# A change to a kernel

A Trainium2 kernel in raw Bass. Each change is traced through the code before it is run; then its result is given, and at the end why.

## The inputs

From the reference program:

~~~python
kernel_name = 'mk_hybrid_d1_jaxref_r4_1b2991'
~~~

The reference program's inputs, by name, type and shape:

~~~text
L0_attn_a_x: float32 [2, 1024, 1024]
L0_attn_a_w_attn: float32 [3072, 1024]
L0_attn_a_w_proj: float32 [1024, 1024]
L0_attn_a_adapter_wte: float32 [10, 1024]
L0_attn_a_gating: float32 [1]
L0_attn_b_Wqk_w: float32 [256, 1024]
L0_attn_b_Wqk_b: float32 [256]
L0_attn_b_Wv_w: float32 [128, 1024]
L0_attn_b_Wv_b: float32 [128]
L0_attn_b_Wo_w: float32 [1024, 128]
L0_attn_b_Wo_b: float32 [1024]
L0_ffn_W_base: float32 [1024, 1024]
L0_ffn_b_base: float32 [1024]
L0_ffn_W_router: float32 [8, 1024]
L0_ffn_b_router: float32 [8]
L0_ffn_lora_A: float32 [8, 1024, 16]
L0_ffn_lora_B: float32 [8, 16, 1024]
~~~

## The kernel

This version passes the check below. Parts that the changes do not touch are left out, as marked.

~~~python
from contextlib import ExitStack
import concourse.bass as bass
from concourse import mybir
F32 = mybir.dt.float32
F32R = mybir.dt.float32r
BF16 = mybir.dt.bfloat16
ALU = mybir.AluOpType
ACT = mybir.ActivationFunctionType
AX = mybir.AxisListType
P = 128
B = 2
T = 1024
C = 1024
TT = T // P
CC = C // P
HALF = 512
NH, HD = 32, 32
G = NH * HD // P
AK = 10
NE, R = 8, 16
NHB, HDB = 8, 16
GB = NHB // 4
EPS = 1e-5
MASKED = -1e30
SCALE_A = HD ** -0.5
SCALE_ADAPTER = C ** -0.5
SCALE_B_OUT = (NHB * HDB) ** -0.5
LAG = 3
RING = 4
AH = 3
PHASES = 11
PRODUCTS = ((0, 0), (0, 1), (1, 0))
class Heads:
    def __init__(self, causal):
        halves = [(t, h) for t in range(TT) for h in range(2)]
        if causal:
            self.main = [(t, max(t * P, h * HALF), (h + 1) * HALF) for t, h in halves if t * P < (h + 1) * HALF]
            self.max = [(t, h * HALF, min((h + 1) * HALF, (t + 1) * P), t if h == 0 else 4 + t)
                        for t, h in halves if h * HALF < (t + 1) * P]
        else:
            self.main = [(t, h * HALF, (h + 1) * HALF) for t, h in halves]
            self.max = [(t, h * HALF, (h + 1) * HALF, t + TT * h) for t, h in halves]
        self.causal = causal
        self.n = len(self.main)
        self.items = self.n + 1
        self.slots = 4 * self.n
        self.groups = G if causal else GB
        self.heads = 4 * self.groups
        self.pair = 1 if causal else 2
        self.lead = self.n + 6
        self.scale = SCALE_A if causal else 1.0
        self.last = [max(i for i, c in enumerate(self.main) if c[1] // HALF == h) for h in range(2)]
HA, HB = Heads(True), Heads(False)
def build_program(nc, x_in, w_qkv, w_proj, adapter, gating, rope_cos, rope_sin, w_base, b_base, w_lora_in,
                  b_router, w_lora_out, wb_qkv, bb_qkv, wb_out, bb_out, out):
    with ExitStack() as ctx:
# ... lines 57 to 68 left out
            def split(self, name, shape):
                return [self(f"{name}_{s}", shape, F32R) for s in ("hi", "lo")]
        def sem(name):
            return ctx.enter_context(nc.semaphore(name))
        def scratch(name, shape):
            return nc.dram_tensor(name, shape, F32, kind="Internal").ap()
        def raw(ap):
            return ap.bitcast(F32)
# ... lines 77 to 87 left out
        X = dense("X", [P, TT, C], F32)
# ... lines 89 to 103 left out
        at = early.split("at", [P, CC, AK])
# ... lines 105 to 120 left out
        att = Region(keep.at)
# ... lines 122 to 125 left out
        qst = att("qst", [98, 4, T], F32R)
        kst = att("kst", [98, 4, T], F32R)
        prob = att("prob", [P, 3, HALF], F32)
        phl = att.split("prob", [P, 2, HALF])
        vst = att("vst", [P, TT, 4, 96], F32R)
        src = [att.split(f"src{p}", [P, T]) for p in "qk"]
        turn = att("turn", [P, T], F32)
        rot = att("rot", [P, T], F32)
        vt = att("vt", [P, T], F32)
        y = att("y", [P, T], F32)
        den = att("den", [P, T], F32)
        rden = att("rden", [P, T], F32)
        y_tmp = att("y_tmp", [32, HALF], F32)
        ak_cur = att("ak_cur", [P, 2, 4 * AK], F32R)
        m_part = att("m_part", [P, 2, 16], F32)
# ... lines 141 to 146 left out
        banks = ctx.enter_context(nc.psum_tensor("banks", [P, 8, HALF], F32))
        AUX = banks[:, 0:2, :].rearrange("p b n -> p (b n)")
# ... lines 149 to 165 left out
        LN_DVE = 8
# ... lines 167 to 182 left out
        SA, SB = AttentionSems("a_"), AttentionSems("b_")
# ... lines 184 to 186 left out
        den_in, r_done, rd_out, rden_in = sem("den_in"), sem("r_done"), sem("rd_out"), sem("rden_in")
        y_mul, yt_out = sem("y_mul"), sem("yt_out")
# ... lines 189 to 201 left out
        SD, SO = DenseSems("d_", 4), DenseSems("o_", 1)
# ... lines 203 to 207 left out
        F_DVE = 14
        out_st = sem("out_st")
        def settle(eng):
            eng.sem_inc(passed, 1)
# ... lines 212 to 275 left out
        def pe_norm(pe, b, n):
            i = 4 * b + n
            for t in range(TT):
# ... lines 279 to 281 left out
                for c in range(CC):
                    last = pe.transpose(norm_bank(t)[:, c, :], xn[:, t % 2, c * P:(c + 1) * P], ident[:])
                last.then_inc(ln_tr, 1)
        def main_bank(k):
            return banks[:, 4 + k % 2, :]
        def max_bank(i):
            return banks[:, 2 + i % 2, :]
        def pe_max(pe, H, S, b, g, v, first=False, last=False):
            j, i = divmod(v, H.n)
            if last and v > H.slots:
                return
            if i == 0 and not (first and v == 0):
                n = H.items * (j - 1) + H.n
                pe.wait_ge(S.m_ready, H.heads * b + 4 * g + j)
                pe.wait_ge(S.max_used, H.items * (H.heads * b + 4 * g) + n - 1)
                pe.transpose(max_bank(n)[0:TT, 0:P], m_part[:, (j - 1) % 2, 0:TT], ident[:]).then_inc(S.max_ready, 1)
            if last and j >= 4:
                return
            n = H.items * j + i
            if i == 0:
                pe.wait_ge(S.stk_in[j % 4], 96 * (H.groups * b + g + j // 4 + 1))
            if not (first and n < 2):
                pe.wait_ge(S.max_used, H.items * (H.heads * b + 4 * g) + n - 1)
            qt, k0, k1, _ = H.max[i]
            diag = H.causal and k1 == (qt + 1) * P
# ... lines 307 to 312 left out
            mm.then_inc(S.max_ready, 1)
        def dve_max(dve, H, S, b, g, v, first=False, last=False):
            j, i = divmod(v, H.n)
            hb = H.heads * b + 4 * g
            if last and v > H.slots:
                return
            if i == 0 and not (first and v == 0):
                n, h = H.items * (j - 1) + H.n, j - 1
                dve.wait_ge(S.max_ready, H.items * hb + n + 1)
                if not (first and h < 2):
                    dve.wait_ge(S.aug_in[h % 2], 32 * (H.heads // 2 * b + 2 * g + h // 2))
                bank = max_bank(n)[0:TT, 0:P]
                dve.tensor_scalar(m_row[0][:, h % 2, :], bank, -1.0, None, ALU.mult).then_inc(S.mh_done, 1)
                dve.wait_ge(S.mh_done, hb + h + 1)
                dve.scalar_tensor_tensor(out=m_row[1][:, h % 2, :], in0=bank, scalar=-1.0,
                                         in1=raw(m_row[0][:, h % 2, :]), op0=ALU.mult,
                                         op1=ALU.subtract).then_inc(S.max_used, 1)
            if last and j >= 4:
                return
            n = H.items * j + i
            _, k0, k1, col = H.max[i]
            dve.wait_ge(S.max_ready, H.items * hb + n + 1)
            dve.tensor_reduce(m_part[:, j % 2, col:col + 1], max_bank(n)[:, 0:k1 - k0], AX.X,
                              ALU.max).then_inc(S.max_used, 1)
            if i == H.n - 1:
                lo, n2 = (4, 4) if H.causal else (0, TT)
                dve.wait_ge(S.max_used, H.items * hb + n + 1)
                dve.tensor_tensor(m_part[:, j % 2, lo:lo + n2], m_part[:, j % 2, lo:lo + n2],
                                  m_part[:, j % 2, 8:8 + n2], ALU.max).then_inc(S.m_ready, 1)
        def sp_max_rows(sp, H, S, b, g, h):
            sp.wait_ge(S.max_used, H.items * (H.heads * b + 4 * g + h + 1))
            settle(sp)
            for s in range(2):
                sp.dma_start(raw(qst[96 + s:97 + s, h % 4, :]), raw(m_row[s][:, h % 2, :])).then_inc(S.aug_in[h % 2], 16)
        def sp_stack(sp, H, S, b, g, h, first=False):
            width = HD if H.causal else HDB
            at_row = h * width if H.causal else (4 * g + h) * width
            rows = slice(at_row, at_row + width)
            if H.causal:
                sp.wait_ge(S.src_lo, 2 * H.groups * b + 2 * g + 2)
            else:
                sp.wait_ge(S.src_lo, 2 * b + 2)
            if not first:
                settle(sp)
                sp.wait_ge(S.pv_done, H.slots * (H.groups * b + g - 1) + H.n * (h + 1))
            settle(sp)
            for stack, part, order in ((qst, 0, (0, 1, 0)), (kst, 1, (0, 0, 1))):
                for i, s in enumerate(order):
                    sp.dma_start(raw(stack[32 * i:32 * i + width, h, :]),
                                 raw(src[part][s][rows, :])).then_inc(S.stk_in[h], 16)
        def pe_scores(pe, H, S, b, g, k, first=False):
            j, c = divmod(k, H.n)
            u = H.slots * (H.groups * b + g) + k
            if c == 0:
                pe.wait_ge(S.aug_in[j % 2], 32 * (H.heads // 2 * b + 2 * g + j // 2 + 1))
            if not (first and k < 2):
                pe.wait_ge(S.exp_done, u - 1)
            kt, q0, q1 = H.main[c]
            diag = H.causal and q0 == kt * P
            bank = main_bank(k)
            mm = pe.matmul(bank[:, 0:q1 - q0], kst[:, j % 4, kt * P:(kt + 1) * P], qst[:, j % 4, q0:q1],
                           start=True, stop=True)
            if diag:
                mm = pe.matmul(bank[:, 0:P], ident16[:], mask_main[:], start=False, stop=True, skip_group_check=True)
            mm.then_inc(S.st_ready, 1)
        def act_exp(act, H, S, b, g, k, ring, first=False):
            kt, q0, q1 = H.main[k % H.n]
            u = H.slots * (H.groups * b + g) + k
            act.wait_ge(S.st_ready, u + 1)
            if not (first and k < 3):
                act.wait_ge(S.lo_done, u - 2)
            act.activation(prob[:, (ring + k) % 3, 0:q1 - q0], main_bank(k)[:, 0:q1 - q0], ACT.Exp,
                           scale=H.scale).then_inc(S.exp_done, 1)
        def act_hi(act, H, S, b, g, k, ring, first=False):
            kt, q0, q1 = H.main[k % H.n]
            u = H.slots * (H.groups * b + g) + k
            act.wait_ge(S.exp_done, u + 1)
            if not (first and k < 2):
                act.wait_ge(S.pv_done, u - 1)
            act.copy(phl[0][:, k % 2, 0:q1 - q0], prob[:, (ring + k) % 3, 0:q1 - q0]).then_inc(S.hi_done, 1)
        def dve_lo(dve, H, S, b, g, k, ring):
            kt, q0, q1 = H.main[k % H.n]
            u = H.slots * (H.groups * b + g) + k
            dve.wait_ge(S.hi_done, u + 1)
            dve.tensor_tensor(phl[1][:, k % 2, 0:q1 - q0], prob[:, (ring + k) % 3, 0:q1 - q0],
                              raw(phl[0][:, k % 2, 0:q1 - q0]), ALU.subtract).then_inc(S.lo_done, 1)
        def pe_pv(pe, H, S, b, g, k, first=False):
            if k < 0:
                g, k = g - 1, k + H.slots
            j, c = divmod(k, H.n)
            kt, q0, q1 = H.main[c]
            half = q0 // HALF
            u = H.slots * (H.groups * b + g) + k
            pe.wait_ge(S.lo_done, u + 1)
            if H.causal:
                v_stat = vst[:, kt, j, :]
                if k == 0:
                    pe.wait_ge(S.v_lo, H.groups * b + g + 1)
            else:
                v_stat = vsb[:, kt, 4 * g + j, :]
            if kt == 0 and j % H.pair == 0 and not (first and j == 0):
                pe.wait_ge(S.y_done, 2 * ((H.heads * b + 4 * g + j) // H.pair if not H.causal else H.heads * b + 4 * g + j)
                           - 1 + half)
            for s in range(2):
                mm = pe.matmul(banks[0:96, 6 + half, q0 - half * HALF:q1 - half * HALF], v_stat,
                               phl[s][:, k % 2, 0:q1 - q0], start=(kt == 0 and s == 0 and j % H.pair == 0),
                               stop=True,
                               skip_group_check=True)
            mm.then_inc(S.pv_done, 1)
        def y_index(H, b, g, j, half):
            per = H.heads // H.pair
            return 2 * (per * b + 4 // H.pair * g + j // H.pair) + half
        def act_y(act, H, S, b, g, j, half, first=False):
            n = y_index(H, b, g, j, half)
            act.wait_ge(S.pv_done, H.slots * (H.groups * b + g) + H.n * j + H.last[half] + 1)
            if not (first and j // H.pair == 0 and half == 0):
                act.wait_ge(S.y_done, n)
            row = 32 * (j % 4) if H.causal else 32 * ((4 * g + j) // 2)
            act.copy(y_tmp[:], banks[32:64, 6 + half, :])
            act.copy(den[row:row + 32, half * HALF:(half + 1) * HALF], banks[64:96, 6 + half, :]).then_inc(S.y_tmp, 1)
        def dve_y(dve, H, S, b, g, j, half):
            n = y_index(H, b, g, j, half)
            dve.wait_ge(S.y_tmp, n + 1)
            row = 32 * (j % 4) if H.causal else 32 * ((4 * g + j) // 2)
            dve.tensor_tensor(y[row:row + 32, half * HALF:(half + 1) * HALF], banks[0:32, 6 + half, :], y_tmp[:],
                              ALU.add).then_inc(S.y_done, 1)
# ... lines 439 to 442 left out
                        yield (AUX[:, h * HALF:(h + 1) * HALF], wq[part][a][:, c, :],
                               xt[x][:, c, h * HALF:(h + 1) * HALF], c == 0 and (a, x) == (0, 0),
                               c == CC - 1 and (a, x) == PRODUCTS[-1])
        Q_SLOTS, K_SLOTS, V_SLOTS = range(2, 10), range(10, 18), range(20, 28)
        PER_SLOT = 6
        def pe_a_part(pe, b, g, p):
            pe.wait_ge(SA.w_lo, 3 * G * b + 3 * g + p + 1)
            if p == 0:
                pe.wait_ge(SA.v_lo, G * b + g)
            else:
                pe.wait_ge(SA.raw_in, 2 * G * b + 2 * g + p)
        def pe_a_adapter(pe, b, g):
            pe.wait_ge(ak_in, G * b + g + 1)
            pe.wait_ge(SA.src_lo, 2 * G * b + 2 * g + 1)
            pe.wait_ge(a_vt_in, G * b + g + 1)
            for h in range(2):
                for n, (a, x) in enumerate(PRODUCTS):
                    mm = pe.matmul(AUX[0:4 * AK, h * HALF:(h + 1) * HALF], ak_cur[:, a, :],
                                   src[0][x][:, h * HALF:(h + 1) * HALF], start=n == 0, stop=n == 2)
            mm.then_inc(asc_ready, 1)
        def dve_a_adapter_keys(dve, b, g, first=False):
            dve.wait_ge(asc_ready, G * b + g)
            dve.tensor_copy(ak_cur[:], raw(ak_all[:, g, :, :])).then_inc(ak_in, 1)
        def pe_a_values(pe, b, g):
            pe.wait_ge(asc_in, G * b + g + 1)
            for t in range(TT):
                mm = pe.transpose(AUX[:, t * P:(t + 1) * P], vt[:, t * P:(t + 1) * P], ident[:])
            mm.then_inc(SA.aux, 1)
        def turned_values():
            return AUX.rearrange("p (t j d) -> p t j d", t=TT, d=HD)
        def act_a_values(act, b, g):
            act.wait_ge(SA.aux, G * b + g + 1)
            act.wait_ge(SA.pv_done, HA.slots * (G * b + g))
            act.copy(vst[:, :, :, 0:HD], turned_values()).then_inc(SA.v_hi, 1)
        def dve_a_values(dve, b, g):
            dve.wait_ge(SA.v_hi, G * b + g + 1)
            dve.tensor_tensor(vst[:, :, :, HD:2 * HD], turned_values(), raw(vst[:, :, :, 0:HD]),
                              ALU.subtract).then_inc(SA.v_lo, 1)
        def act_a_copy_out(act, b, g, p):
            if p < 3:
                act.wait_ge(SA.proj_done, 3 * G * b + 3 * g + p + 1)
            else:
                act.wait_ge(asc_ready, G * b + g + 1)
            if p == 2:
                act.copy(vt[:], AUX).then_inc(a_vt_in, 1)
                return
            if p == 0:
                act.wait_ge(asc_out, 16 * (G * b + g))
# ... lines 491 to 497 left out
        def act_a_rope_hi(act, b, g, p):
            act.wait_ge(rope_done, 2 * G * b + 2 * g + p + 1)
            act.wait_ge(SA.stk_in[3], 96 * (G * b + g))
            act.copy(src[p][0][:], turn[:]).then_inc(SA.src_hi, 1)
        def dve_a_rope(dve, b, g, p):
            n = 2 * G * b + 2 * g + p
            dve.wait_ge(SA.raw_in, n + 1)
            dve.wait_ge(rope_done, n)
            settle(dve)
            dve.stream_shuffle(rot[:], turn[:], [(i + HD // 2) % HD for i in range(HD)]).then_inc(turned, 1)
            dve.wait_ge(turned, n + 1)
            dve.tensor_tensor(rot[:], rot[:], sin[:], ALU.mult).then_inc(sin_done, 1)
        def pool_a_rope(pool, b, g, p):
            n = 2 * G * b + 2 * g + p
            pool.wait_ge(turned, n + 1)
            pool.tensor_tensor(turn[:], turn[:], cos[:], ALU.mult).then_inc(cos_done, 1)
            pool.wait_ge(cos_done, n + 1)
            pool.wait_ge(sin_done, n + 1)
            pool.tensor_tensor(turn[:], turn[:], rot[:], ALU.add).then_inc(rope_done, 1)
            pool.wait_ge(SA.src_hi, n + 1)
            pool.tensor_tensor(src[p][1][:], turn[:], raw(src[p][0][:]), ALU.subtract).then_inc(SA.src_lo, 1)
        def sp_a_weights(sp, b, g, p):
            n = 3 * G * b + 3 * g + p
            sp.wait_ge(SA.w_lo, n)
            settle(sp)
            sp.dma_start(wq_raw[:], w_qkv[g, p]).then_inc(SA.w_in, 16)
        def pool_a_weights(pool, b, g, p, first=False):
# ... lines 525 to 547 left out
        def dve_a_result_reciprocals(dve, b, g):
            n = G * b + g
            dve.wait_ge(den_in, 16 * n + 16)
            dve.wait_ge(rd_out, 16 * n)
            dve.reciprocal(r_col[:], d_col[:]).then_inc(r_done, 1)
        def pool_a_result(pool, b, g):
            n = G * b + g
            pool.wait_ge(rden_in, 64 * n + 64)
            pool.tensor_tensor(rden[:], y[:], rden[:], ALU.mult).then_inc(y_mul, 1)
# ... lines 557 to 565 left out
        def pe_a_group(pe, b, g, first, more):
# ... lines 567 to 569 left out
            for k in range(HA.slots):
                if k + 1 < HA.slots or more:
                    pe_scores(pe, HA, SA, b, g, k + 1)
                if k == 0:
                    pe_a_values(pe, b, g)
                pe_max(pe, HA, SA, b, g, k + HA.lead, last=not more)
                for slots, p, products in parts:
                    if k not in slots:
                        continue
                    if k == slots[0]:
                        pe_a_part(pe, b, g + 1, p)
                    for _ in range(PER_SLOT):
                        o, a, x, start, stop = next(products)
                        mm = pe.matmul(o, a, x, start=start, stop=stop)
                    if k == slots[-1]:
                        mm.then_inc(SA.proj_done, 1)
                if k == 34 and more:
                    pe_a_adapter(pe, b, g + 1)
                if k > 0 or not first:
                    pe_pv(pe, HA, SA, b, g, k - 1, first)
        def act_a_group(act, b, g, first, more):
            for k in range(HA.slots):
                if k + 1 < HA.slots or more:
                    act_exp(act, HA, SA, b, g, k + 1, 0, first)
                act_hi(act, HA, SA, b, g, k, 0, first)
                if k == 0:
                    act_a_values(act, b, g)
                j, c = divmod(k, HA.n)
                if c == 10:
                    if j == 0 and not first:
                        act.wait_ge(den_in, 16 * (G * b + g))
                    act_y(act, HA, SA, b, g, j, 0, first)
                if c == 0 and k > 0:
                    act_y(act, HA, SA, b, g, j - 1, 1, first)
                if k == 0 and not first:
                    act_y(act, HA, SA, b, g - 1, 3, 1)
                if more:
                    for at_k, p in ((10, 0), (18, 1), (28, 2), (35, 3)):
                        if k == at_k:
                            act_a_copy_out(act, b, g + 1, p)
                    for at_k, p in ((15, 0), (23, 1)):
                        if k == at_k:
                            act_a_rope_hi(act, b, g + 1, p)
        def dve_a_group(dve, b, g, first, more):
            for k in range(HA.slots):
                dve_max(dve, HA, SA, b, g, k + HA.lead, last=not more)
                dve_lo(dve, HA, SA, b, g, k, 0)
                if k == 0:
                    dve_a_values(dve, b, g)
                j, c = divmod(k, HA.n)
                if c == 10:
                    if j == 0:
                        dve.wait_ge(y_mul, G * b + g)
                    dve_y(dve, HA, SA, b, g, j, 0)
                if c == 0 and k > 0:
                    dve_y(dve, HA, SA, b, g, j - 1, 1)
                if k == 0 and not first:
                    dve_y(dve, HA, SA, b, g - 1, 3, 1)
                if k == 3 and not first:
                    dve_a_result_reciprocals(dve, b, g - 1)
                if more:
                    if k in (11, 19):
                        dve_a_rope(dve, b, g + 1, 0 if k == 11 else 1)
                    if k == 30:
                        dve_a_adapter_keys(dve, b, g + 1)
        def pool_a_group(pool, b, g, first, more):
            if not first:
                pool_a_result(pool, b, g - 1)
            for p in range(3):
                if more and p < 2:
                    pool_a_rope(pool, b, g + 1, p)
                if more >= 2:
                    pool_a_weights(pool, b, g + 2, p)
        def sp_a_group(sp, b, g, first, more):
            for k in range(HA.slots):
                if k in (0, 15, 22) and more >= 2:
                    sp_a_weights(sp, b, g + 2, (0, 15, 22).index(k))
                if k == 1:
                    sp_stack(sp, HA, SA, b, g, 3, first)
                if k == 2 and not first:
                    sp_a_result_denominators(sp, b, g - 1)
                if k == 10 and not first:
                    sp_a_result_store(sp, b, g - 1)
                if k in (26, 27, 38) and more:
                    sp_stack(sp, HA, SA, b, g + 1, (26, 27, 38).index(k))
                if (k + 6) % HA.n == 0 and ((k + 6) // HA.n < 4 or more):
                    sp_max_rows(sp, HA, SA, b, g, (k + 6) // HA.n)
                if k == 36 and more:
                    sp_a_adapter_store(sp, b, g + 1)
        def groups(eng, b, body):
            body(eng, b, 0, True, G - 1)
            with eng.Fori(1, G - 2) as g:
                body(eng, b, g, False, 2)
            body(eng, b, G - 2, False, 1)
            body(eng, b, G - 1, False, 0)
# ... lines 665 to 693 left out
            pool_a_result(pool, b, G - 1)
        def pe_a(pe, b):
            for p in range(3):
                pe_a_part(pe, b, 0, p)
                for o, a, x, start, stop in pe_project(p):
                    mm = pe.matmul(o, a, x, start=start, stop=stop)
                mm.then_inc(SA.proj_done, 1)
            pe_a_adapter(pe, b, 0)
            pe.wait_ge(SA.fill, 2 * b + 2)
            for v in range(HA.lead):
                pe_max(pe, HA, SA, b, 0, v, first=True)
            pe_scores(pe, HA, SA, b, 0, 0, first=True)
            groups(pe, b, pe_a_group)
            pe_pv(pe, HA, SA, b, G, -1)
        def act_a(act, b):
            act_a_copy_out(act, b, 0, 0)
            act_a_rope_hi(act, b, 0, 0)
            act_a_copy_out(act, b, 0, 1)
            act_a_rope_hi(act, b, 0, 1)
            act_a_copy_out(act, b, 0, 2)
            act_a_copy_out(act, b, 0, 3)
            act_exp(act, HA, SA, b, 0, 0, 0, first=True)
            groups(act, b, act_a_group)
            act_y(act, HA, SA, b, G - 1, 3, 1)
        def dve_a(dve, b):
            dve.wait_ge(tab_in, 32 * b + 32)
            for p in range(2):
                dve_a_rope(dve, b, 0, p)
            dve_a_adapter_keys(dve, b, 0)
            for v in range(HA.lead):
                dve_max(dve, HA, SA, b, 0, v, first=True)
            groups(dve, b, dve_a_group)
            dve_y(dve, HA, SA, b, G - 1, 3, 1)
            dve_a_result_reciprocals(dve, b, G - 1)
        CH_ROWS = [min(3, G - 3 * c) * 4 * AK for c in range(AH)]
        def sp_adapter(sp, b):
# ... lines 730 to 1034 left out
        def sp_b(sp, b):
# ... lines 1036 to 1044 left out
            for g in range(GB):
                for k in range(HB.slots):
                    if g + 1 < GB and k in (18, 34, 50):
                        sp_stack(sp, HB, SB, b, g + 1, (18, 34, 50).index(k))
                    if g and k == 1:
                        sp_stack(sp, HB, SB, b, g, 3)
                    if (k + 6) % HB.n == 0 and ((k + 6) // HB.n < 4 or g + 1 < GB):
                        sp_max_rows(sp, HB, SB, b, g, (k + 6) // HB.n)
        def pool_b(pool, b):
            for i, (part, value) in enumerate(((qst[0:96, :, :], 0.0), (kst[0:96, :, :], 0.0), (kst[96:98, :, :], 1.0))):
                pool.memset(raw(part), value).then_inc(SB.fill, 1)
                pool.wait_ge(SB.fill, 8 * b + i + 1)
                settle(pool)
# ... lines 1058 to 1063 left out
        def pe_b(pe, b):
# ... lines 1065 to 1080 left out
            for g in range(GB):
                for k in range(HB.slots):
                    if k + 1 < HB.slots or g + 1 < GB:
                        pe_scores(pe, HB, SB, b, g, k + 1)
                    pe_max(pe, HB, SB, b, g, k + HB.lead, last=g == GB - 1)
                    if k or g:
                        pe_pv(pe, HB, SB, b, g, k - 1, g == 0)
            pe_pv(pe, HB, SB, b, GB, -1)
        def act_b(act, b):
            for p in range(3):
                act.wait_ge(SB.w_in, 16 * (3 * b + p) + 16)
# ... lines 1092 to 1107 left out
            for g in range(GB):
                ring = HB.slots * g % 3
                for k in range(HB.slots):
                    if k + 1 < HB.slots or g + 1 < GB:
                        act_exp(act, HB, SB, b, g, k + 1, ring, g == 0)
                    act_hi(act, HB, SB, b, g, k, ring, g == 0)
                    if k % (2 * HB.n) == 0 and (k or g):
                        for half in range(2):
                            act_y(act, HB, SB, b, *((g, k // HB.n - 1) if k else (g - 1, 3)), half, g == 0)
            for half in range(2):
                act_y(act, HB, SB, b, GB - 1, 3, half)
            act.wait_ge(by_y, b + 1)
            act.copy(xt[0][:, 0, :], y[:]).then_inc(by_hi, 1)
        def turned_b(odd):
            return AUX.rearrange("p (t j d) -> p t j d", t=TT, d=HDB)[:, :, odd::2, :]
        def dve_b(dve, b):
# ... lines 1124 to 1137 left out
            for g in range(GB):
                ring = HB.slots * g % 3
                for k in range(HB.slots):
                    dve_max(dve, HB, SB, b, g, k + HB.lead, last=g == GB - 1)
                    dve_lo(dve, HB, SB, b, g, k, ring)
                    if k % (2 * HB.n) == 0 and (k or g):
                        for half in range(2):
                            dve_y(dve, HB, SB, b, *((g, k // HB.n - 1) if k else (g - 1, 3)), half)
            for half in range(2):
                dve_y(dve, HB, SB, b, GB - 1, 3, half)
            dve.wait_ge(SB.y_done, NHB * (b + 1))
            dve.reciprocal(rden[:], den[:]).then_inc(by_r, 1)
            dve.wait_ge(by_r, b + 1)
            dve.scalar_tensor_tensor(out=y[:], in0=y[:], scalar=SCALE_B_OUT, in1=rden[:], op0=ALU.mult,
# ... lines 1152 to 1283 left out
def kernel(L0_attn_a_x, L0_attn_a_w_attn, L0_attn_a_w_proj, L0_attn_a_adapter_wte, L0_attn_a_gating,
# ... lines 1285 to 1293 left out
    halves = lambda w_: f32(w_).reshape(2, HALF, CC, P).transpose(0, 3, 2, 1)
# ... lines 1295 to 1301 left out
    arrays = {
# ... lines 1303 to 1307 left out
        "rope_cos": np.tile(np.concatenate([cos_t, cos_t]), (4, 1)),
        "rope_sin": np.tile(np.concatenate([-sin_t, sin_t]), (4, 1)),
# ... lines 1310 to 1321 left out
    for name, a in arrays.items():
        arrays[name] = np.ascontiguousarray(a)
        args[name] = nc.dram_tensor(name + "_dram", a.shape, F32, kind="ExternalInput").ap()
    args["out"] = nc.dram_tensor("out_dram", (B, T, C), F32, kind="ExternalOutput").ap()
# ... lines 1326 to 1329 left out
~~~

## The check

Each version is built for the chip and then run in the instruction-level simulator with its race detector on. The run must end, and the outputs must be finite and agree with the reference within bounds. A version can fail by a data race, a semaphore race, a deadlock, NaN or inf, wrong values, a read of memory that it has not written, or a refusal by the build. The simulator fills memory that was never written with NaN and refuses most reads of bytes that still belong to an earlier tile. The race detector takes semaphore waits and drains, with what follows from them, as order. Queue order serves between TensorE's matmuls and transposes, except in the row-tile case below; on another engine it does not order a compute instruction's write after an earlier compute instruction's read, whatever the distance. It also counts as data races, when nothing orders them, two engines on one PSUM bank and 32-partition quadrant, reads included; two matmuls from different row tiles of one tiling mode into one bank and quadrant; and two Pool instructions in which different Q7 cores both read or both write the same 16 partitions, the cores being counted from each operand's start partition. A wait on an engine's compute instruction covers its earlier compute instructions. Most reads of SBUF or PSUM bytes last written under another tensor's name are refused, padding included.

## Change 1, to the kernel above

~~~diff
--- before.py
+++ after.py
@@ -32,14 +32,16 @@
 PRODUCTS = ((0, 0), (0, 1), (1, 0))
 class Heads:
     def __init__(self, causal):
-        halves = [(t, h) for t in range(TT) for h in range(2)]
         if causal:
-            self.main = [(t, max(t * P, h * HALF), (h + 1) * HALF) for t, h in halves if t * P < (h + 1) * HALF]
-            self.max = [(t, h * HALF, min((h + 1) * HALF, (t + 1) * P), t if h == 0 else 4 + t)
-                        for t, h in halves if h * HALF < (t + 1) * P]
+            order = ((0, 1), (1, 1), (7, 1), (0, 0), (2, 1), (6, 1), (3, 1), (2, 0), (5, 1), (4, 1), (1, 0), (3, 0))
         else:
-            self.main = [(t, h * HALF, (h + 1) * HALF) for t, h in halves]
-            self.max = [(t, h * HALF, (h + 1) * HALF, t + TT * h) for t, h in halves]
+            order = ((0, 1), *((t + h, h) for t in range(TT - 1) for h in (1, 0)), (TT - 1, 0))
+        self.main = [(t, max(t * P, h * HALF) if causal else h * HALF, (h + 1) * HALF) for t, h in order]
+        if causal:
+            order = ((2, 0), (3, 0), (4, 0), (0, 0), (5, 0), (6, 0), (6, 1), (1, 0), (7, 0), (5, 1), (4, 1), (7, 1))
+            self.max = [(t, h * HALF, min((h + 1) * HALF, (t + 1) * P), t if h == 0 else 4 + t) for t, h in order]
+        else:
+            self.max = [(t, h * HALF, (h + 1) * HALF, t + TT * h) for t in range(TT) for h in range(2)]
         self.causal = causal
         self.n = len(self.main)
         self.items = self.n + 1
@@ -126,7 +128,7 @@
         qst = att("qst", [98, 4, T], F32R)
         kst = att("kst", [98, 4, T], F32R)
         prob = att("prob", [P, 3, HALF], F32)
-        phl = att.split("prob", [P, 2, HALF])
+        phl = att.split("prob", [P, 3, HALF])
         vst = att("vst", [P, TT, 4, 96], F32R)
         src = [att.split(f"src{p}", [P, T]) for p in "qk"]
         turn = att("turn", [P, T], F32)
@@ -134,7 +136,7 @@
         vt = att("vt", [P, T], F32)
         y = att("y", [P, T], F32)
         den = att("den", [P, T], F32)
-        rden = att("rden", [P, T], F32)
+        rden = vt
         y_tmp = att("y_tmp", [32, HALF], F32)
         ak_cur = att("ak_cur", [P, 2, 4 * AK], F32R)
         m_part = att("m_part", [P, 2, 16], F32)
@@ -284,20 +286,26 @@
                 last.then_inc(ln_tr, 1)
         def main_bank(k):
             return banks[:, 4 + k % 2, :]
+        def max_index(H, j, i, first):
+            if i == 0:
+                return 0 if first and j == 0 else H.items * j - 1
+            return H.items * j + i
+        def turn_index(H, j, last):
+            return H.items * j - (1 if last and j == 4 else 0)
         def max_bank(i):
             return banks[:, 2 + i % 2, :]
         def pe_max(pe, H, S, b, g, v, first=False, last=False):
             j, i = divmod(v, H.n)
-            if last and v > H.slots:
+            if last and v > H.slots + 1:
                 return
-            if i == 0 and not (first and v == 0):
-                n = H.items * (j - 1) + H.n
+            if i == 1 and not (first and v == 1):
+                n = turn_index(H, j, last)
                 pe.wait_ge(S.m_ready, H.heads * b + 4 * g + j)
                 pe.wait_ge(S.max_used, H.items * (H.heads * b + 4 * g) + n - 1)
                 pe.transpose(max_bank(n)[0:TT, 0:P], m_part[:, (j - 1) % 2, 0:TT], ident[:]).then_inc(S.max_ready, 1)
             if last and j >= 4:
                 return
-            n = H.items * j + i
+            n = max_index(H, j, i, first)
             if i == 0:
                 pe.wait_ge(S.stk_in[j % 4], 96 * (H.groups * b + g + j // 4 + 1))
             if not (first and n < 2):
@@ -313,11 +321,11 @@
             mm.then_inc(S.max_ready, 1)
         def dve_max(dve, H, S, b, g, v, first=False, last=False):
             j, i = divmod(v, H.n)
+            if last and v > H.slots + 1:
+                return
             hb = H.heads * b + 4 * g
-            if last and v > H.slots:
-                return
-            if i == 0 and not (first and v == 0):
-                n, h = H.items * (j - 1) + H.n, j - 1
+            if i == 1 and not (first and v == 1):
+                n, h = turn_index(H, j, last), j - 1
                 dve.wait_ge(S.max_ready, H.items * hb + n + 1)
                 if not (first and h < 2):
                     dve.wait_ge(S.aug_in[h % 2], 32 * (H.heads // 2 * b + 2 * g + h // 2))
@@ -329,7 +337,7 @@
                                          op1=ALU.subtract).then_inc(S.max_used, 1)
             if last and j >= 4:
                 return
-            n = H.items * j + i
+            n = max_index(H, j, i, first)
             _, k0, k1, col = H.max[i]
             dve.wait_ge(S.max_ready, H.items * hb + n + 1)
             dve.tensor_reduce(m_part[:, j % 2, col:col + 1], max_bank(n)[:, 0:k1 - k0], AX.X,
@@ -339,8 +347,8 @@
                 dve.wait_ge(S.max_used, H.items * hb + n + 1)
                 dve.tensor_tensor(m_part[:, j % 2, lo:lo + n2], m_part[:, j % 2, lo:lo + n2],
                                   m_part[:, j % 2, 8:8 + n2], ALU.max).then_inc(S.m_ready, 1)
-        def sp_max_rows(sp, H, S, b, g, h):
-            sp.wait_ge(S.max_used, H.items * (H.heads * b + 4 * g + h + 1))
+        def sp_max_rows(sp, H, S, b, g, h, last=False):
+            sp.wait_ge(S.max_used, H.items * (H.heads * b + 4 * g) + turn_index(H, h + 1, last) + 1)
             settle(sp)
             for s in range(2):
                 sp.dma_start(raw(qst[96 + s:97 + s, h % 4, :]), raw(m_row[s][:, h % 2, :])).then_inc(S.aug_in[h % 2], 16)
@@ -387,18 +395,18 @@
             kt, q0, q1 = H.main[k % H.n]
             u = H.slots * (H.groups * b + g) + k
             act.wait_ge(S.exp_done, u + 1)
-            if not (first and k < 2):
-                act.wait_ge(S.pv_done, u - 1)
-            act.copy(phl[0][:, k % 2, 0:q1 - q0], prob[:, (ring + k) % 3, 0:q1 - q0]).then_inc(S.hi_done, 1)
+            if not (first and k < 3):
+                act.wait_ge(S.pv_done, u - 2)
+            act.copy(phl[0][:, (ring + k) % 3, 0:q1 - q0], prob[:, (ring + k) % 3, 0:q1 - q0]).then_inc(S.hi_done, 1)
         def dve_lo(dve, H, S, b, g, k, ring):
             kt, q0, q1 = H.main[k % H.n]
             u = H.slots * (H.groups * b + g) + k
             dve.wait_ge(S.hi_done, u + 1)
-            dve.tensor_tensor(phl[1][:, k % 2, 0:q1 - q0], prob[:, (ring + k) % 3, 0:q1 - q0],
-                              raw(phl[0][:, k % 2, 0:q1 - q0]), ALU.subtract).then_inc(S.lo_done, 1)
-        def pe_pv(pe, H, S, b, g, k, first=False):
+            dve.tensor_tensor(phl[1][:, (ring + k) % 3, 0:q1 - q0], prob[:, (ring + k) % 3, 0:q1 - q0],
+                              raw(phl[0][:, (ring + k) % 3, 0:q1 - q0]), ALU.subtract).then_inc(S.lo_done, 1)
+        def pe_pv(pe, H, S, b, g, k, ring, first=False):
             if k < 0:
-                g, k = g - 1, k + H.slots
+                g, k, ring = g - 1, k + H.slots, ring - H.slots
             j, c = divmod(k, H.n)
             kt, q0, q1 = H.main[c]
             half = q0 // HALF
@@ -406,26 +414,25 @@
             pe.wait_ge(S.lo_done, u + 1)
             if H.causal:
                 v_stat = vst[:, kt, j, :]
-                if k == 0:
-                    pe.wait_ge(S.v_lo, H.groups * b + g + 1)
+                if c == 0 and j in (0, 3):
+                    pe.wait_ge(S.v_lo, 2 * (H.groups * b + g) + (1 if j == 0 else 2))
             else:
                 v_stat = vsb[:, kt, 4 * g + j, :]
             if kt == 0 and j % H.pair == 0 and not (first and j == 0):
-                pe.wait_ge(S.y_done, 2 * ((H.heads * b + 4 * g + j) // H.pair if not H.causal else H.heads * b + 4 * g + j)
-                           - 1 + half)
+                pe.wait_ge(S.y_done, y_index(H, b, g, j, half) - 1)
             for s in range(2):
                 mm = pe.matmul(banks[0:96, 6 + half, q0 - half * HALF:q1 - half * HALF], v_stat,
-                               phl[s][:, k % 2, 0:q1 - q0], start=(kt == 0 and s == 0 and j % H.pair == 0),
+                               phl[s][:, (ring + k) % 3, 0:q1 - q0], start=(kt == 0 and s == 0 and j % H.pair == 0),
                                stop=True,
                                skip_group_check=True)
             mm.then_inc(S.pv_done, 1)
         def y_index(H, b, g, j, half):
             per = H.heads // H.pair
-            return 2 * (per * b + 4 // H.pair * g + j // H.pair) + half
+            return 2 * (per * b + 4 // H.pair * g + j // H.pair) + 1 - half
         def act_y(act, H, S, b, g, j, half, first=False):
             n = y_index(H, b, g, j, half)
             act.wait_ge(S.pv_done, H.slots * (H.groups * b + g) + H.n * j + H.last[half] + 1)
-            if not (first and j // H.pair == 0 and half == 0):
+            if not (first and j // H.pair == 0 and half == 1):
                 act.wait_ge(S.y_done, n)
             row = 32 * (j % 4) if H.causal else 32 * ((4 * g + j) // 2)
             act.copy(y_tmp[:], banks[32:64, 6 + half, :])
@@ -443,12 +450,20 @@
                         yield (AUX[:, h * HALF:(h + 1) * HALF], wq[part][a][:, c, :],
                                xt[x][:, c, h * HALF:(h + 1) * HALF], c == 0 and (a, x) == (0, 0),
                                c == CC - 1 and (a, x) == PRODUCTS[-1])
-        Q_SLOTS, K_SLOTS, V_SLOTS = range(2, 10), range(10, 18), range(20, 28)
-        PER_SLOT = 6
-        def pe_a_part(pe, b, g, p):
+        Q_SLOTS, K_SLOTS, V_SLOTS = range(2, 10), range(11, 19), range(21, 29)
+        COPY_OUT = (10, 19, 29, 37)
+        ROPE_DVE, ROPE_HI = (12, 21), (15, 24)
+        ADAPTER, TURN_V = 36, 40
+        Y_CHUNK = ((1, 0), (0, 2))
+        RECIPROCALS = 5
+        WEIGHTS, STACKS = (0, 32, 37), (26, 27, 38, 1)
+        DENOMINATORS, STORE, ADAPTER_STORE = 4, 12, 39
+        PROJECTION = 6 * CC
+        def pe_a_part(pe, b, g, p, first=False):
             pe.wait_ge(SA.w_lo, 3 * G * b + 3 * g + p + 1)
             if p == 0:
-                pe.wait_ge(SA.v_lo, G * b + g)
+                if not first:
+                    pe.wait_ge(SA.v_lo, 2 * (G * b + g))
             else:
                 pe.wait_ge(SA.raw_in, 2 * G * b + 2 * g + p)
         def pe_a_adapter(pe, b, g):
@@ -468,22 +483,30 @@
             for t in range(TT):
                 mm = pe.transpose(AUX[:, t * P:(t + 1) * P], vt[:, t * P:(t + 1) * P], ident[:])
             mm.then_inc(SA.aux, 1)
-        def turned_values():
-            return AUX.rearrange("p (t j d) -> p t j d", t=TT, d=HD)
-        def act_a_values(act, b, g):
+        def turned_values(part):
+            heads = slice(0, 3) if part == 0 else slice(3, 4)
+            return heads, AUX.rearrange("p (t j d) -> p t j d", t=TT, d=HD)[:, :, heads, :]
+        def act_a_values(act, b, g, part, first=False):
             act.wait_ge(SA.aux, G * b + g + 1)
-            act.wait_ge(SA.pv_done, HA.slots * (G * b + g))
-            act.copy(vst[:, :, :, 0:HD], turned_values()).then_inc(SA.v_hi, 1)
-        def dve_a_values(dve, b, g):
-            dve.wait_ge(SA.v_hi, G * b + g + 1)
-            dve.tensor_tensor(vst[:, :, :, HD:2 * HD], turned_values(), raw(vst[:, :, :, 0:HD]),
+            if not first:
+                act.wait_ge(SA.pv_done, HA.slots * (G * b + g - 1) + HA.n * (3 + part))
+            if part:
+                act.wait_ge(SA.v_lo, 2 * (G * b + g) + 1)
+            heads, values = turned_values(part)
+            act.copy(vst[:, :, heads, 0:HD], values).then_inc(SA.v_hi, 1)
+        def dve_a_values(dve, b, g, part):
+            dve.wait_ge(SA.v_hi, 2 * (G * b + g) + part + 1)
+            heads, values = turned_values(part)
+            dve.tensor_tensor(vst[:, :, heads, HD:2 * HD], values, raw(vst[:, :, heads, 0:HD]),
                               ALU.subtract).then_inc(SA.v_lo, 1)
-        def act_a_copy_out(act, b, g, p):
+        def act_a_copy_out(act, b, g, p, first=False):
             if p < 3:
                 act.wait_ge(SA.proj_done, 3 * G * b + 3 * g + p + 1)
             else:
                 act.wait_ge(asc_ready, G * b + g + 1)
             if p == 2:
+                if not first:
+                    act.wait_ge(yt_out, 16 * (G * b + g - 1))
                 act.copy(vt[:], AUX).then_inc(a_vt_in, 1)
                 return
             if p == 0:
@@ -570,91 +593,95 @@
             for k in range(HA.slots):
                 if k + 1 < HA.slots or more:
                     pe_scores(pe, HA, SA, b, g, k + 1)
-                if k == 0:
-                    pe_a_values(pe, b, g)
                 pe_max(pe, HA, SA, b, g, k + HA.lead, last=not more)
                 for slots, p, products in parts:
                     if k not in slots:
                         continue
                     if k == slots[0]:
                         pe_a_part(pe, b, g + 1, p)
-                    for _ in range(PER_SLOT):
+                    at, n = slots.index(k), len(slots)
+                    for _ in range(PROJECTION * at // n, PROJECTION * (at + 1) // n):
                         o, a, x, start, stop = next(products)
                         mm = pe.matmul(o, a, x, start=start, stop=stop)
                     if k == slots[-1]:
                         mm.then_inc(SA.proj_done, 1)
-                if k == 34 and more:
+                if k == ADAPTER and more:
                     pe_a_adapter(pe, b, g + 1)
-                if k > 0 or not first:
-                    pe_pv(pe, HA, SA, b, g, k - 1, first)
+                if k == TURN_V and more:
+                    pe_a_values(pe, b, g + 1)
+                if k > 1 or not first:
+                    pe_pv(pe, HA, SA, b, g, k - 2, 0, first)
         def act_a_group(act, b, g, first, more):
             for k in range(HA.slots):
                 if k + 1 < HA.slots or more:
                     act_exp(act, HA, SA, b, g, k + 1, 0, first)
                 act_hi(act, HA, SA, b, g, k, 0, first)
-                if k == 0:
-                    act_a_values(act, b, g)
+                for at_k, p in zip(COPY_OUT, range(4)):
+                    if k == at_k and more:
+                        act_a_copy_out(act, b, g + 1, p, first)
                 j, c = divmod(k, HA.n)
-                if c == 10:
-                    if j == 0 and not first:
-                        act.wait_ge(den_in, 16 * (G * b + g))
-                    act_y(act, HA, SA, b, g, j, 0, first)
-                if c == 0 and k > 0:
-                    act_y(act, HA, SA, b, g, j - 1, 1, first)
-                if k == 0 and not first:
-                    act_y(act, HA, SA, b, g - 1, 3, 1)
+                for half, at_c in Y_CHUNK:
+                    if c == at_c and j > 0:
+                        if j == 1 and half == 1 and not first:
+                            act.wait_ge(den_in, 16 * (G * b + g))
+                        act_y(act, HA, SA, b, g, j - 1, half, first)
+                    elif c == at_c and not first:
+                        act_y(act, HA, SA, b, g - 1, 3, half)
+                if k == 1 and not first:
+                    act_a_values(act, b, g, 1)
+                if k == TURN_V + 1 and more:
+                    act_a_values(act, b, g + 1, 0)
                 if more:
-                    for at_k, p in ((10, 0), (18, 1), (28, 2), (35, 3)):
-                        if k == at_k:
-                            act_a_copy_out(act, b, g + 1, p)
-                    for at_k, p in ((15, 0), (23, 1)):
+                    for at_k, p in zip(ROPE_HI, range(2)):
                         if k == at_k:
                             act_a_rope_hi(act, b, g + 1, p)
         def dve_a_group(dve, b, g, first, more):
             for k in range(HA.slots):
                 dve_max(dve, HA, SA, b, g, k + HA.lead, last=not more)
                 dve_lo(dve, HA, SA, b, g, k, 0)
-                if k == 0:
-                    dve_a_values(dve, b, g)
                 j, c = divmod(k, HA.n)
-                if c == 10:
-                    if j == 0:
-                        dve.wait_ge(y_mul, G * b + g)
-                    dve_y(dve, HA, SA, b, g, j, 0)
-                if c == 0 and k > 0:
-                    dve_y(dve, HA, SA, b, g, j - 1, 1)
-                if k == 0 and not first:
-                    dve_y(dve, HA, SA, b, g - 1, 3, 1)
-                if k == 3 and not first:
+                for half, at_c in Y_CHUNK:
+                    if c == at_c and j > 0:
+                        if j == 1 and half == 1 and not first:
+                            dve.wait_ge(y_mul, G * b + g)
+                        dve_y(dve, HA, SA, b, g, j - 1, half)
+                    elif c == at_c and not first:
+                        dve_y(dve, HA, SA, b, g - 1, 3, half)
+                if k == 1 and not first:
+                    dve_a_values(dve, b, g, 1)
+                if k == TURN_V + 1 and more:
+                    dve_a_values(dve, b, g + 1, 0)
+                if k == RECIPROCALS and not first:
                     dve_a_result_reciprocals(dve, b, g - 1)
                 if more:
-                    if k in (11, 19):
-                        dve_a_rope(dve, b, g + 1, 0 if k == 11 else 1)
+                    if k in ROPE_DVE:
+                        dve_a_rope(dve, b, g + 1, ROPE_DVE.index(k))
                     if k == 30:
                         dve_a_adapter_keys(dve, b, g + 1)
         def pool_a_group(pool, b, g, first, more):
             if not first:
                 pool_a_result(pool, b, g - 1)
+            for p in range(2):
+                if more:
+                    pool_a_rope(pool, b, g + 1, p)
             for p in range(3):
-                if more and p < 2:
-                    pool_a_rope(pool, b, g + 1, p)
                 if more >= 2:
                     pool_a_weights(pool, b, g + 2, p)
         def sp_a_group(sp, b, g, first, more):
             for k in range(HA.slots):
-                if k in (0, 15, 22) and more >= 2:
-                    sp_a_weights(sp, b, g + 2, (0, 15, 22).index(k))
-                if k == 1:
+                if k in WEIGHTS and more >= 2:
+                    sp_a_weights(sp, b, g + 2, WEIGHTS.index(k))
+                if k == STACKS[3]:
                     sp_stack(sp, HA, SA, b, g, 3, first)
-                if k == 2 and not first:
+                if k == DENOMINATORS and not first:
                     sp_a_result_denominators(sp, b, g - 1)
-                if k == 10 and not first:
+                if k == STORE and not first:
                     sp_a_result_store(sp, b, g - 1)
-                if k in (26, 27, 38) and more:
-                    sp_stack(sp, HA, SA, b, g + 1, (26, 27, 38).index(k))
-                if (k + 6) % HA.n == 0 and ((k + 6) // HA.n < 4 or more):
-                    sp_max_rows(sp, HA, SA, b, g, (k + 6) // HA.n)
-                if k == 36 and more:
+                if k in STACKS[:3] and more:
+                    sp_stack(sp, HA, SA, b, g + 1, STACKS.index(k))
+                if (k + 5) % HA.n == 0 and ((k + 5) // HA.n < 4 or more):
+                    sp_max_rows(sp, HA, SA, b, g, (k + 5) // HA.n, last=not more)
+                if k == ADAPTER_STORE and more:
                     sp_a_adapter_store(sp, b, g + 1)
         def groups(eng, b, body):
             body(eng, b, 0, True, G - 1)
@@ -694,36 +721,44 @@
             pool_a_result(pool, b, G - 1)
         def pe_a(pe, b):
             for p in range(3):
-                pe_a_part(pe, b, 0, p)
+                pe_a_part(pe, b, 0, p, first=True)
                 for o, a, x, start, stop in pe_project(p):
                     mm = pe.matmul(o, a, x, start=start, stop=stop)
                 mm.then_inc(SA.proj_done, 1)
             pe_a_adapter(pe, b, 0)
+            pe_a_values(pe, b, 0)
             pe.wait_ge(SA.fill, 2 * b + 2)
             for v in range(HA.lead):
                 pe_max(pe, HA, SA, b, 0, v, first=True)
             pe_scores(pe, HA, SA, b, 0, 0, first=True)
             groups(pe, b, pe_a_group)
-            pe_pv(pe, HA, SA, b, G, -1)
+            for k in (-2, -1):
+                pe_pv(pe, HA, SA, b, G, k, 0)
         def act_a(act, b):
             act_a_copy_out(act, b, 0, 0)
             act_a_rope_hi(act, b, 0, 0)
             act_a_copy_out(act, b, 0, 1)
             act_a_rope_hi(act, b, 0, 1)
-            act_a_copy_out(act, b, 0, 2)
+            act_a_copy_out(act, b, 0, 2, first=True)
             act_a_copy_out(act, b, 0, 3)
+            for part in range(2):
+                act_a_values(act, b, 0, part, first=True)
             act_exp(act, HA, SA, b, 0, 0, 0, first=True)
             groups(act, b, act_a_group)
-            act_y(act, HA, SA, b, G - 1, 3, 1)
+            for half in (1, 0):
+                act_y(act, HA, SA, b, G - 1, 3, half)
         def dve_a(dve, b):
             dve.wait_ge(tab_in, 32 * b + 32)
             for p in range(2):
                 dve_a_rope(dve, b, 0, p)
             dve_a_adapter_keys(dve, b, 0)
+            for part in range(2):
+                dve_a_values(dve, b, 0, part)
             for v in range(HA.lead):
                 dve_max(dve, HA, SA, b, 0, v, first=True)
             groups(dve, b, dve_a_group)
-            dve_y(dve, HA, SA, b, G - 1, 3, 1)
+            for half in (1, 0):
+                dve_y(dve, HA, SA, b, G - 1, 3, half)
             dve_a_result_reciprocals(dve, b, G - 1)
         CH_ROWS = [min(3, G - 3 * c) * 4 * AK for c in range(AH)]
         def sp_adapter(sp, b):
@@ -1048,8 +1083,8 @@
                         sp_stack(sp, HB, SB, b, g + 1, (18, 34, 50).index(k))
                     if g and k == 1:
                         sp_stack(sp, HB, SB, b, g, 3)
-                    if (k + 6) % HB.n == 0 and ((k + 6) // HB.n < 4 or g + 1 < GB):
-                        sp_max_rows(sp, HB, SB, b, g, (k + 6) // HB.n)
+                    if (k + 5) % HB.n == 0 and ((k + 5) // HB.n < 4 or g + 1 < GB):
+                        sp_max_rows(sp, HB, SB, b, g, (k + 5) // HB.n, last=g + 1 == GB)
         def pool_b(pool, b):
             for i, (part, value) in enumerate(((qst[0:96, :, :], 0.0), (kst[0:96, :, :], 0.0), (kst[96:98, :, :], 1.0))):
                 pool.memset(raw(part), value).then_inc(SB.fill, 1)
@@ -1083,9 +1118,10 @@
                     if k + 1 < HB.slots or g + 1 < GB:
                         pe_scores(pe, HB, SB, b, g, k + 1)
                     pe_max(pe, HB, SB, b, g, k + HB.lead, last=g == GB - 1)
-                    if k or g:
-                        pe_pv(pe, HB, SB, b, g, k - 1, g == 0)
-            pe_pv(pe, HB, SB, b, GB, -1)
+                    if k > 1 or g:
+                        pe_pv(pe, HB, SB, b, g, k - 2, HB.slots * g, g == 0)
+            for k in (-2, -1):
+                pe_pv(pe, HB, SB, b, GB, k, HB.slots * GB)
         def act_b(act, b):
             for p in range(3):
                 act.wait_ge(SB.w_in, 16 * (3 * b + p) + 16)
@@ -1111,10 +1147,10 @@
                     if k + 1 < HB.slots or g + 1 < GB:
                         act_exp(act, HB, SB, b, g, k + 1, ring, g == 0)
                     act_hi(act, HB, SB, b, g, k, ring, g == 0)
-                    if k % (2 * HB.n) == 0 and (k or g):
-                        for half in range(2):
-                            act_y(act, HB, SB, b, *((g, k // HB.n - 1) if k else (g - 1, 3)), half, g == 0)
-            for half in range(2):
+                    for half, at_c in Y_CHUNK:
+                        if k % (2 * HB.n) == at_c and (k > at_c or g):
+                            act_y(act, HB, SB, b, *((g, k // HB.n - 1) if k > at_c else (g - 1, 3)), half, g == 0)
+            for half in (1, 0):
                 act_y(act, HB, SB, b, GB - 1, 3, half)
             act.wait_ge(by_y, b + 1)
             act.copy(xt[0][:, 0, :], y[:]).then_inc(by_hi, 1)
@@ -1140,10 +1176,10 @@
                 for k in range(HB.slots):
                     dve_max(dve, HB, SB, b, g, k + HB.lead, last=g == GB - 1)
                     dve_lo(dve, HB, SB, b, g, k, ring)
-                    if k % (2 * HB.n) == 0 and (k or g):
-                        for half in range(2):
-                            dve_y(dve, HB, SB, b, *((g, k // HB.n - 1) if k else (g - 1, 3)), half)
-            for half in range(2):
+                    for half, at_c in Y_CHUNK:
+                        if k % (2 * HB.n) == at_c and (k > at_c or g):
+                            dve_y(dve, HB, SB, b, *((g, k // HB.n - 1) if k > at_c else (g - 1, 3)), half)
+            for half in (1, 0):
                 dve_y(dve, HB, SB, b, GB - 1, 3, half)
             dve.wait_ge(SB.y_done, NHB * (b + 1))
             dve.reciprocal(rden[:], den[:]).then_inc(by_r, 1)
~~~

### Trace

1. The diff, in order.
 - `Heads`: explicit orders for `main` and `max`; `last` follows from them.
 - `phl`: three slots instead of two. `rden` becomes `vt`.
 - `max_index`/`turn_index`: the max transpose moves to i==1. This touches banks 2/3, `max_ready`, `max_used`, `m_ready` and `m_row`; `sp_max_rows` gets a new threshold.
 - `act_hi`, `dve_lo`, `pe_pv`: slot (ring+k)%3, with `pv_done` u-2.
 - `y_index`: half 1 comes before half 0.
 - Values: split in two parts, with `v_hi`/`v_lo` at two per group.
 - `act_a_copy_out`: p==2 waits on `yt_out`.
 - Slot tables move; PV runs two slots behind; Pool does both ropes before weights; the prologues, tails and phase B follow.

2. Orders. Causal `main` has h=1 with t=0,1,7,2,6,3,5,4 and h=0 with t=0,2,1,3: 12 chunks, none missing. (0,1) is index 0 and (0,0) is index 3, each first in its bank and 512 wide. The Trainium skill's PSUM page says a first matmul clears the written bits of its bank; here each clear precedes its own accumulations. `last` is 11 for half 0 and 9 for half 1. Causal `max` has h=0 with t=0..7 and h=1 with t=6,5,4,7, columns 0..7 and 8..11, as the combine expects. Phase B `main` is (0,1),(1,1),(0,0),...,(7,1),(6,0),(7,0): 16 chunks, with last 15 and 13. Complete.

3. Does the max numbering stay dense? In the prologue, j=0 gives n=0..11, j=1,i=0 gives 13-1=12, the turn at v=13 is 13, and i=1 is 14. Later j=2,i=0 is 25 and its turn 26. In a middle group k=47 gives v=65 (j=5, i=5), n=70; the next group starts at v=18, n=19, plus 52 is 71. In the last group j=3,i=11 is 50, v=48 returns, and v=49 turns with `H.items * j - (1 if last and j == 4 else 0)` = 51. That is 52 per group and no gap. Group bases 52 and 68 are even, so bank parity holds.

4. Row threshold: h=0 waits 14, h=3 in the last group 52, otherwise 53, each the turn's own increment. SP calls it at k=7,19,31,43; DVE turns at v=25,37,49,61, which is k=7,19,31,43. Scores for head 1 are issued at slot 11, after that. Phase B: v=33 is k=11, and (11+5)%16==0. `m_part` parity (j-1)%2 is read by the transpose before j+1,i=0 writes it, since DVE waits `max_ready` of the turn. No cycle.

5. `phl` slots. Hi at k writes slot k%3 after `act.wait_ge(S.pv_done, u - 2)`, so pv u-3, the previous user, is done. `first` skips k=0,1,2, which have none. Lo follows `hi_done`. PE adds ring to k; for k<0, (ring-slots)+(k+slots) equals ring+k. For causal, 48%3=0; for B, 64g%3 matches ACT and DVE modulo 3. Space: +2 x 2048 bytes for `phl`, -4096 for `rden`; net zero.

6. Y order. n is 2m for half 1 and 2m+1 for half 0. PE's wait n-1 demands the previous same-half item (n-2) done. Head 1: act_y half 1 of head 0 at slot 12 needs pv 10 items; pv 9 is issued at PE slot 11. Half 0 at slot 14 needs 12; pv 11 is issued at slot 13. PE starts (0,1) of head 1 at slot 14 and (0,0) at slot 17, after DVE's slots 12 and 14. Can PE write a bank while it is read? After index 9 only (1,0) and (3,0) follow, both bank 6, and bank 7 restarts behind `y_done`. B: half 1 at k=32 needs 30 (pv 29 at slot 31), half 0 at k=34 needs 32 (slot 33). `y_tmp` reuse waits `y_done >= n`. Ordered.

7. `den` and `y`. Head 0's first write is now slot 12, j==1 and half==1, where `den_in` and `y_mul` are waited. Head 3 of the previous group finishes at slot 2; SP handles denominators at 4, DVE reciprocals at 5, store at 12. The bodies of the two SP functions are left out. DVE at 12 waits on `y_mul`, Pool on `rden_in`; nothing SP does by k=12 in printed order needs DVE past slot 7. That does not close a loop.

8. Aliasing `rden = vt`. Is `vt` still live when rden lands? rden for g-1 follows `r_done` (DVE slot 5 of g). DVE had earlier waited `v_hi` of part 0 at slot 41, ACT before that `SA.aux`, hence the transposes that read `vt` are finished. Conversely the copy at 29 waits `yt_out >= 16*(G*b+g)`, all stores through g-1. `pe_a_values` at 40 therefore reads V. In B the reciprocal into it follows `y_done`, after all PV. Across phases the barriers are in left-out lines.

9. Values. Part 0 for g+1 at slot 41: `pv_done` base+36, pv 35 issued at slot 37. Part 1 at slot 1: base+48, pv 47 at PE slot 1, whose lo came at DVE slot 47. ACT part 1 waits `v_lo` 2n+1, so ACT and DVE never read AUX together; the PSUM page counts even two reads as a collision. PE Q at slot 2 waits `v_lo` 2*(G*b+g+1), both parts. Head 3 waits +2, head 0 +1. Good.

10. Prologue. PE now turns V before the maxima. `asc_in` counts one per group; its increment is in left-out lines of ACT's copy-out or nearby. Step size one excludes a DMA increment, and ACT issues copy-out 3 before its values, so the printed order gives no cycle. ACT writes `vst` columns 0..31 before PE's `fill` wait; the fill itself is left out, columns 64..95 being the ones the printed lines leave unwritten.

11. Slot tables. Copy-outs 10,19,29,37 follow the projections ending at 9,18,28 and the adapter at 36. DVE ropes at 12,21, ACT hi at 15,24, SP stacks at 26,27,38. `PROJECTION` is 48 over 8 slots, six each, as before. SP at 32 waits w_lo of part 0, which needs w_in from k=0 and Pool after rope 1; at 37 likewise for part 1; at the next k=0 part 2. No circular wait.

12. Operands: `turned_values` gives [128,8,3,32] or [128,8,1,32]; DVE takes one PSUM and one SBUF input. Local `at` in `pe_a_group` shadows an outer name not used in its printed lines.

13. Weighing. No printed line yields a fault. The riskiest access is the DMA and copy sharing `vt`, closed by `act.wait_ge(yt_out, 16 * (G * b + g - 1))` one way and by the `SA.aux`–`v_hi` chain the other. What remains is the left-out fill and phase barriers. The forecast is a pass.

Verdict before the run: it passes the check (chance of passing: 82 in 100).

### Result

The version passed the check.

## Why change 1 passed

A near version failed with a data race:

~~~text
PsumBankConflict: PSUM bank conflict (core 0): PE WRITE(banks) and the earlier DVE READ(banks) both use PSUM bank 6, partitions 0-31, and nothing orders them: the earlier instruction is DVE instruction #1395 and engine PE is only synchronized with DVE instructions through #1394.
Prior Instruction I-8762 : DVE TensorTensor wait:S[b_y_tmp]>=R[DVE_tmp_8759] out=[dt.float32@y_118_set:[[1024, 32], [1, 512]]] in=[dt.float32@banks_set+3072:[[4096, 32], [1, 512]], dt.float32@y_tmp_120_set:[[512, 32], [1, 512]]] op=AluOpType.add  update:S[b_y_done]++1
[cut]
~~~

From that version to this one:

~~~diff
--- before.py
+++ after.py
@@ -36,5 +36,5 @@
             order = ((0, 1), (1, 1), (7, 1), (0, 0), (2, 1), (6, 1), (3, 1), (2, 0), (5, 1), (4, 1), (1, 0), (3, 0))
         else:
-            order = ((0, 1), *((t + 1 - h, h) for t in range(TT - 1) for h in (1, 0)), (TT - 1, 0))
+            order = ((0, 1), *((t + h, h) for t in range(TT - 1) for h in (1, 0)), (TT - 1, 0))
         self.main = [(t, max(t * P, h * HALF) if causal else h * HALF, (h + 1) * HALF) for t, h in order]
         if causal:
~~~

The place most easily broken is the non-causal `order`, because `pe_pv` hangs the bank guard on a chunk value: `if kt == 0 and j % H.pair == 0` waits on `y_done`, and `start=(kt == 0 ...)` clears the bank. Each half must therefore meet its t=0 chunk before any other. With `(t + h, h)` the list is (0,1), (1,1), (0,0), ..., (7,1), (6,0), (7,0): all 16 chunks once, (0,1) at index 0 and (0,0) at index 2, each first in its bank.

The near version's `(t + 1 - h, h)` yields (0,1), (0,1), (1,0), ..., (6,1), (7,0), (7,0). Chunk (0,0) never occurs, so bank 6 gets neither the wait nor the start. Index 0 waits for `y_index(...) - 1` in half 1, which covers bank 7's earlier add but not the following half-0 add. The message fits: the DVE add waiting on `b_y_tmp` reads bank 6, and PE is synchronized only through #1394, one short of #1395. The PE writer is not named; the (1,0) matmul is likely. Wrong sums from the missing and doubled chunks would follow too (not run).

The rule, two engines on one bank and quadrant must be ordered, stands in the message and in the Trainium skill's PSUM page.

On a chip. No chip run of this version is shown, and a pass in the simulator leaves that open.

The trace in hindsight. The forecast was right. Step 2 decided it by writing out phase B's list with "last 15 and 13", which recounts correctly; step 6 supplied the `y_done` guard, though it spells out the restart only for the causal heads. Step 13 ranked the `vt` sharing as riskiest, while the near failure lay in the chunk order. Steps 7, 8, 10 and 11 rest partly on left-out lines (the SP store and denominators, phase barriers, the `vst` fill, Pool weights), and step 10 infers who increments `asc_in` from its threshold. The pass settles these for the simulator.

To carry over. When a chunk order is rewritten and a wait or start flag is keyed to a chunk value such as `kt == 0`, expand the generator by hand and check that every bank meets that chunk exactly once and first.
